# A change to a kernel

A Trainium2 kernel in raw Bass for eight cores. Each change is traced through the code before it is run; then its result is given, and at the end why.

## The inputs

From the reference program:

~~~python
kernel_name = 'mk_sandwich_d1_jaxref_1024_839b81'
~~~

The reference program's inputs, by name, type and shape, before any split over the cores:

~~~text
L0_attn_x: float32 [16, 2048, 1024]
L0_attn_z_q: float32 [1024, 1024]
L0_attn_b_q: float32 [1024]
L0_attn_z_k: float32 [1024, 1024]
L0_attn_b_k: float32 [1024]
L0_attn_w_v: float32 [1024, 1024]
L0_attn_b_v: float32 [1024]
L0_ffn_W_r: float32 [1024, 1024]
L0_ffn_W_k: float32 [1024, 1024]
L0_ffn_W_v: float32 [1024, 1024]
L0_ffn_mu_r: float32 [1024]
L0_ffn_mu_k: float32 [1024]
~~~

## The kernel

This version passes the check below. Parts that the changes do not touch are left out, as marked.

~~~python
import numpy as np
import concourse.bass as bass
import concourse.mybir as mybir
from concourse.bass_utils import run_bass_kernel_spmd
from contextlib import ExitStack
F32 = mybir.dt.float32
BF16 = mybir.dt.bfloat16
AF = mybir.ActivationFunctionType
ALU = mybir.AluOpType
D = 1024
SEQ = 2048
NSEQ = 2
NH = 16
NCH = 8
QB = 512
NQB = SEQ // QB
NKC = SEQ // 128
EPS = 1e-5
NPT = 6
HROW = 80
AHEAD = 1.6
SET_EXP_TANH = 0
SET_LN_EXP = 6
ENGINES = ("t", "v", "s", "g", "y")
class Prog:
    def __init__(self):
        self.ops = {e: [] for e in ENGINES}
        self.cnt = {}
        self.seen = {e: {} for e in ENGINES}
        self.now = 0.0
        self.busy = {e: 0.0 for e in ENGINES}
        self.eta = {}
    def emit(self, eng, fn, waits, sem, inc, d=0.1, lat=0.0):
        need = {}
        at = max(self.now, self.busy[eng])
        for tok in waits:
            if tok is None:
                continue
# ... lines 39 to 46 left out
        tok = None
# ... lines 48 to 53 left out
    def till(self, *toks):
        return max([0.0] + [self.eta.get(t, 0.0) + 0.05 - self.now
                            for t in toks if t is not None])
class Merge:
    def __init__(self, p):
        self.p = p
        self.live = []
        self.n = 0
    def add(self, gen, delay=0.0):
        self.n += 1
        self.live.append([self.p.now + delay, self.n, gen])
    def run(self, until):
        while not until():
            best = min(self.live, key=lambda x: (x[0], x[1]))
            self.p.now = max(self.p.now, best[0])
            try:
                dt = next(best[2])
                best[0] = self.p.now + max(dt, 0.0)
                self.n += 1
                best[1] = self.n
            except StopIteration:
                self.live.remove(best)
                if not self.live:
                    return
def build_nc():
# ... lines 79 to 81 left out
    x_in = nc.dram_tensor("x", [NSEQ, SEQ, D], F32, kind="ExternalInput").ap()
    w_in = {n: nc.dram_tensor(n, [D, D], F32, kind="ExternalInput").ap()
            for n in ["zq", "zk", "wvT", "wrT", "wkT", "wfT"]}
    pp_in = {n: nc.dram_tensor(n, [128, NCH], F32, kind="ExternalInput").ap()
             for n in ["bq", "bk", "mur", "muk"]}
    bv_in = nc.dram_tensor("bv", [128, D], F32, kind="ExternalInput").ap()
    ones_in = nc.dram_tensor("ones", [128, 128], F32,
                             kind="ExternalInput").ap()
    ident_in = nc.dram_tensor("ident", [128, 128], F32,
                              kind="ExternalInput").ap()
    out_d = nc.dram_tensor("out", [NSEQ, SEQ, D], F32,
                           kind="ExternalOutput").ap()
    s_q = [nc.dram_tensor("s_q%d" % s, [NCH, 128, SEQ], BF16,
                          kind="Internal").ap() for s in range(NSEQ)]
    s_k = [nc.dram_tensor("s_k%d" % s, [NCH, 128, SEQ], BF16,
                          kind="Internal").ap() for s in range(NSEQ)]
    s_v = [nc.dram_tensor("s_v%d" % s, [NCH, 128, NKC * 130], BF16,
                          kind="Internal").ap() for s in range(NSEQ)]
    s_att = [nc.dram_tensor("s_att%d" % s, [SEQ, D], BF16,
                            kind="Internal").ap() for s in range(NSEQ)]
    def sb(name, free, dtype, stack=es):
        return stack.enter_context(nc.sbuf_tensor(name, [128, free], dtype))
    w_sb = [sb("w%d" % i, NCH * D, BF16) for i in range(3)]
# ... lines 105 to 110 left out
    SM = {n: i for i, n in enumerate(
# ... lines 112 to 114 left out
    def smcol(name, i=None):
        j = SM[name]
        a = smc[:, j * NCH:(j + 1) * NCH]
        return a if i is None else a[:, i:i + 1]
    C_LNHALF, C_MHALF = 0, 4
    ksl = [sb("ksl%d" % i, SEQ, BF16) for i in range(2)]
    qsl = [sb("qsl%d" % i, QB, BF16) for i in range(2)]
    vsl = [sb("vsl%d" % i, NKC * 130 + 64, BF16) for i in range(2)]
    pt = [sb("pt%d" % i, 1024, BF16) for i in range(NPT)]
    af = [sb("af%d" % i, QB, BF16) for i in range(4)]
    attn_tm = sb("attn_tm", 4 * NH * HROW, BF16)
    rc = sb("rc", 4 * NH, F32)
    att_st = [sb("att_st%d" % i, D, BF16) for i in range(2)]
    psc = [es.enter_context(nc.psum_tensor("psc%d" % i, [128, 1024], F32))
           for i in range(2)]
    p_att = [es.enter_context(nc.psum_tensor("p_att%d" % i, [128, 512], F32))
             for i in range(2)]
    p_fil = [es.enter_context(nc.psum_tensor("p_fil%d" % i, [128, 512], F32))
# ... lines 133 to 136 left out
    bank_free = [None] * 8
    ring = {"n": 8, "at": 0}
    bank_busy = [False] * 8
    bank_at = [0] * 8
    def take_bank():
        idle = [i for i in range(ring["n"]) if not bank_busy[i]]
        if not idle:
            return None
        i = min(idle, key=lambda k: bank_at[k])
        bank_busy[i] = True
        return i
    def give_bank(i, tok):
        ring["at"] += 1
        bank_at[i] = ring["at"]
        bank_busy[i] = False
        bank_free[i] = tok
    sems = {}
    def T(fn, waits=(), inc=0, d=0.217):
        return p.emit("t", fn, waits, "t", inc, d)
    def V(fn, waits=(), d=0.7):
        return p.emit("v", fn, waits, "v", 1, d)
    def S(fn, waits=(), d=0.65):
        return p.emit("s", fn, waits, "s", 1, d)
    def G(fn, waits=(), d=0.7):
        return p.emit("g", fn, waits, "g", 1, d)
    def dma(queue, fn, sem, waits=(), lat=3.0, d=None):
        return p.emit(queue, fn, waits, "d_" + sem, 16,
                      d or (0.5 if queue == "y" else 0.9), lat)
    alone = {"act": True}
    def on_act(ds, dv):
        return alone["act"] and p.busy["s"] + ds < p.busy["v"] + dv
    def pe_ready(ahead=0.25):
        return p.busy["t"] - p.now - ahead
    act_set = {"now": None}
    def need_set(k):
        if act_set["now"] != k:
            act_set["now"] = k
            p.emit("s", lambda s, k=k: s.add_instruction(
                mybir.InstLoadActFuncSet(
                    name=nc.get_next_instruction_name(), act_func_set_id=k,
                    ins=[], outs=[])), (), None, 0)
    def load_w(slot, name, waits=()):
        return dma("g", lambda g: g.dma_start(
            out=w_sb[slot][:].rearrange("p (c d) -> p c d", c=NCH),
            in_=w_in[name].rearrange("(c p) d -> p c d", p=128)),
            "w%d" % slot, waits, 30.0)
    def wchunk(slot, ci, lo, hi):
        return w_sb[slot][:, ci * D + lo:ci * D + hi]
    need_set(SET_LN_EXP)
    tk_c = [dma("g", lambda g: g.dma_start(out=ident_bf[:], in_=ident_in),
                "c0"),
            dma("g", lambda g: g.dma_start(out=ones_bf[:], in_=ones_in),
                "c1")]
    W = {}
    for n in ["bq", "bk", "mur", "muk"]:
        tk_c.append(dma("y", lambda y, n=n: y.dma_start(
            out=smcol(n), in_=pp_in[n]), "c_" + n))
    tk_bv = dma("g", lambda g: g.dma_start(out=bv_row[:], in_=bv_in), "c2")
    tk_cst = V(lambda v: v.memset(cst[:, C_LNHALF:C_LNHALF + 1],
                                  float(np.log(0.5))))
    tk_cst = V(lambda v: v.memset(cst[:, C_MHALF:C_MHALF + 4], -0.5))
    tk_cst = V(lambda v: v.memset(ones_row[:], 1.0 / 128))
    for i in range(2):
        tk_vpad = V(lambda v, i=i: v.memset(
            vsl[i][:, NKC * 130:NKC * 130 + 64], 0.0))
    for i in range(4):
        tk_afpad = V(lambda v, i=i: v.memset(af[i][64:96, :], 0.0))
    es_a = ExitStack()
    xa = [sb("xa%d" % i, D, F32, es_a) for i in range(3)]
    xn_tm = [sb("xn_tm%d" % i, D, BF16, es_a) for i in range(2)]
    xn_fm = [sb("xn_fm%d" % i, NCH * QB, BF16, es_a) for i in range(4)]
# ... lines 208 to 211 left out
    lamb = [sb("lamb%d" % i, QB, F32, es_a) for i in range(4)]
    w8 = [sb("w8_%d" % i, NCH * QB, BF16, es_a) for i in range(3)]
    bh = [sb("bh%d" % i, NCH * QB // 2, BF16, es_a) for i in range(4)]
    a_sc = sb("a_sc", QB, F32, es_a)
    a_scb = [sb("a_scb%d" % i, QB, BF16, es_a) for i in range(2)]
    v_st = [sb("v_st%d" % i, NH * 65, BF16, es_a) for i in range(3)]
    for i in range(3):
        tk_vone = V(lambda v, i=i: v.memset(
            v_st[i][:].rearrange("p (h x) -> p h x", x=65)[:, :, 64:65],
            1.0))
    def first_weights():
        yield p.till(lnA["xtok"][2])
        for slot, n in enumerate(["zk", "wvT", "zq"]):
            W[n] = load_w(slot, n, [lnA["xtok"][2] if n == "zk" else None])
            yield p.till(W[n]) - 1.0
    def norm_setup(which):
        slot, b, zn = (0, "bk", "znk") if which == "k" else (2, "bq", "znq")
        cq, sq, tz, ns = (("cqk", "sqk", "tzk", "nsk") if which == "k"
                          else ("cqq", "sqq", "tzq", "nsq"))
        while ("zk" if which == "k" else "zq") not in W:
            yield 0.3
        wz = W["zk" if which == "k" else "zq"]
        yield p.till(wz)
        bi = take_bank()
        while bi is None:
            yield 0.2
            bi = take_bank()
        tok = A["w8_free"][2]
        for h in range(2):
            t0 = V(lambda v, h=h: v.tensor_mul(
                w8[2][:], w_sb[slot][:, h * 4 * D:(h + 1) * 4 * D],
                w_sb[slot][:, h * 4 * D:(h + 1) * 4 * D]), [wz, tok], 2.3)
            yield p.till(t0)
            for dc in range(NCH):
                for ci in range(4):
                    tok = T(lambda t, dc=dc, ci=ci, h=h: t.matmul(
                        banks[bi][:, h * NCH + dc:h * NCH + dc + 1],
                        w8[2][:, ci * D + dc * 128:ci * D + (dc + 1) * 128],
                        ones_bf[:, 0:1], start=(ci == 0), stop=(ci == 3),
                        skip_group_check=True), [t0, tk_c[1], bank_free[bi]],
                        1 if (ci == 3 and dc == NCH - 1) else 0, 0.06)
            yield p.till(tok)
        A["w8_free"][2] = tok
        tk0 = V(lambda v: v.tensor_copy(smcol("tmp1"),
                                        banks[bi][:, NCH:2 * NCH]),
                [tok, A.get("tmp")], 0.2)
        tk1 = V(lambda v: v.scalar_tensor_tensor(
            smcol(zn), banks[bi][:, 0:NCH], 1e-30, smcol("tmp1"),
            ALU.max, ALU.add), [tk0], 0.2)
        give_bank(bi, tk1)
        tk2 = S(lambda s: s.activation(smcol(zn), smcol(zn), AF.Ln), [tk1],
                0.2)
        tk3 = S(lambda s: s.activation(smcol(zn), smcol(zn), AF.Exp,
                                       scale=0.5), [tk2], 0.2)
        e0 = S(lambda s: s.activation(smcol("tmp0"), smcol(b), AF.Exp,
                                      scale=2.0), tk_c + [A.get("tmp")], 0.2)
        e1 = S(lambda s: s.activation(smcol("tmp1"), smcol(b), AF.Exp,
                                      scale=-2.0), tk_c + [tk1], 0.2)
        yield p.till(e1)
        tk4 = V(lambda v: v.tensor_scalar(smcol(zn), smcol(zn), 1e-15, None,
                                          ALU.max), [tk3], 0.2)
        V(lambda v: v.tensor_scalar(smcol(tz), smcol(zn), 2.0, None,
                                    ALU.mult), [tk4], 0.2)
        V(lambda v: v.tensor_scalar(smcol("m" + tz), smcol(zn), -2.0, None,
# ... lines 276 to 280 left out
        d2 = V(lambda v: v.tensor_add(smcol("tmp0"), smcol("tmp0"),
                                      smcol("tmp1")), [d0], 0.2)
        d3 = V(lambda v: v.tensor_scalar(smcol("tmp0"), smcol("tmp0"), 0.5,
                                         None, ALU.mult), [d2], 0.2)
        d4 = V(lambda v: v.reciprocal(smcol("tmp1"), smcol(zn)), [tk4, d2],
               0.2)
        d5 = V(lambda v: v.tensor_mul(smcol(cq), smcol("tmp0"),
                                      smcol("tmp1")), [d3, d4], 0.2)
        d6 = V(lambda v: v.reciprocal(smcol("tmp1"), smcol("tmp0")),
               [d3, d5], 0.2)
        d7 = V(lambda v: v.tensor_mul(smcol("tmp1"), smcol("tmp1"),
                                      smcol(zn)), [d6], 0.2)
        d8 = V(lambda v: v.scalar_tensor_tensor(
            smcol(ns), smcol("tmp1"), -1.0, smcol(sq), ALU.mult, ALU.mult),
            [d7, d1], 0.2)
        A["tmp"] = d8
        A["norm_" + which] = d8
    A = {"xn": {}, "xnf_free": [None] * 4, "lam": {}, "lam_free":
         [None] * 4, "w8_free": [None] * 3, "w8_i": 0, "w8_busy":
         [False] * 3, "tail": [], "v_free": [None] * 3, "bh_free":
         [None] * 4, "xa_free": [None] * 3, "xtm_free": [None, None],
         "st_i": 0, "kst": {}, "vst": {}, "qst": {}, "done": {},
         "sc_free": None, "sc_busy": False, "ev": {}, "v_busy": [False] * 3, "scb_free": [None, None], "dg_free": None,
         "a_mv_free": [None, None], "proj_done": {}, "used": {}, "tails": 0,
         "bh_busy": {0: False, 2: False}}
    lnA = {"xtok": {}}
    def load_xa(s, b, tt):
        n = (s * NQB + b) * 4 + tt
        i = n % 3
        lnA["xtok"][n] = dma("y", lambda y: y.dma_start(
            out=xa[i][:], in_=x_in[s, b * QB + tt * 128:
                                   b * QB + (tt + 1) * 128, :]),
            "xa%d" % i, [A["xa_free"][i]], 6.0)
    def a_ln(s, b, gap):
        par = b % 2
        mv, sm = a_mv[par], a_sm[par]
        base = (s * NQB + b) * 4
        tk_mv = []
        mvt = mv[:].rearrange("p (t k) -> p t k", k=2)
        for tt in range(4):
            n = base + tt
            if n not in lnA["xtok"]:
                load_xa(s, b, tt)
            yield p.till(lnA["xtok"][n])
            st = a_st[tt]
            tk = []
            for h in range(2):
                tk.append(V(lambda v, h=h, st=st, i=n % 3: v.bn_stats(
                    st[:, h * 6:(h + 1) * 6],
                    xa[i][:, h * 512:(h + 1) * 512]),
                    [lnA["xtok"][n]], 0.68))
                yield gap
            tk_mv.append(V(lambda v, st=st, tt=tt: v.bn_aggr(
                mv[:, tt * 2:tt * 2 + 2],
                st[:].rearrange("p (k x) -> p k x", x=6)),
                tk + [A["a_mv_free"][par]], 0.2))
            ve = V(lambda v, tt=tt: v.tensor_scalar(
                sm[:, tt:tt + 1], mv[:, tt * 2 + 1:tt * 2 + 2], EPS, None,
# ... lines 339 to 348 left out
            tk_n = V(lambda v, i=n % 3, j=j, tt=tt: v.tensor_scalar(
                xn_tm[j][:], xa[i][:], sm[:, 4 + tt:5 + tt],
                sm[:, 8 + tt:9 + tt], ALU.mult, ALU.add),
                [nm, A["xtm_free"][j]], 0.82)
            A["xa_free"][n % 3] = tk_n
            yield gap
            A["xtm_free"][j] = dma("y", lambda y, j=j, tt=tt:
                                   y.dma_start_transpose(
                xn_fm[b][:].rearrange("p (c t) -> p c t", c=NCH)
                [:, :, tt * 128:(tt + 1) * 128], xn_tm[j][:]),
                "xp%d" % j, [tk_n, A["xnf_free"][b]], 3.0, 1.3)
            A["xn"].setdefault((s, b), []).append(A["xtm_free"][j])
            n2 = n + 3
            if n2 < (s + 1) * NQB * 4:
                load_xa(s, (n2 // 4) % NQB, n2 % 4)
        r4 = sm[:, 4:8]
        u = sm[:, 12:16]
# ... lines 366 to 371 left out
        A["a_mv_free"][par] = l4
        yield p.till(A["dg_free"])
        ld = None
        for tt in range(4):
            ld = V(lambda v, tt=tt: v.tensor_scalar(
# ... lines 377 to 392 left out
        A["lam"][(s, b)] = tl
    def group(lhs, rhs, waits, late, extra=None):
        bi = take_bank()
        while bi is None:
            yield 0.1
            bi = take_bank()
        tok = None
        yield p.till(*waits, bank_free[bi])
        if extra:
            T(lambda t, bi=bi: t.matmul(
                banks[bi], extra[0], extra[1], start=True, stop=False,
                skip_group_check=True),
                list(waits) + [extra[2], tk_cst, bank_free[bi]])
        for ci in range(NCH):
            while p.busy["t"] > p.now + (AHEAD if late() else 0.25):
                yield pe_ready(AHEAD if late() else 0.25)
            tok = T(lambda t, ci=ci, bi=bi: t.matmul(
                banks[bi], lhs(ci), rhs(ci),
                start=(ci == 0 and not extra),
                stop=(ci == NCH - 1), skip_group_check=True),
                list(waits) + [bank_free[bi]], 1 if ci == NCH - 1 else 0)
            fill["n"] += 1
            yield 0.0
# ... lines 416 to 419 left out
        slot = 0 if which == "k" else 2
        cq, sq, ns = (("cqk", "sqk", "nsk") if which == "k"
                      else ("cqq", "sqq", "nsq"))
        wt = W["zk" if which == "k" else "zq"]
# ... lines 424 to 433 left out
        for dc in range(NCH):
# ... lines 435 to 442 left out
    def ball_evict(un, dc, bi, tok, cq, sq, ns):
# ... lines 444 to 451 left out
        if on_act(0.63, 0.41):
            un["tok"][dc] = S(lambda s_: s_.activation(
                w8[wi][:, dc * QB:(dc + 1) * QB],
                w8[wi][:, dc * QB:(dc + 1) * QB], AF.Identity,
                scale=smcol(cq, dc), bias=smcol(sq, dc)), [tu], 0.63)
        else:
            un["tok"][dc] = V(lambda v: v.tensor_scalar(
                w8[wi][:, dc * QB:(dc + 1) * QB],
                w8[wi][:, dc * QB:(dc + 1) * QB],
                smcol(cq, dc), smcol(sq, dc), ALU.mult, ALU.add),
                [tu], 0.41)
        A["ev"][(s, b)] = A["ev"].get((s, b), 0) + 1
        if A["ev"][(s, b)] == 2 * NCH:
            A["lam_free"][b] = tu
    def a_proj_v(s, b, late):
        xf = xn_fm[b][:].rearrange("p (c t) -> p c t", c=NCH)
        for tt in range(4):
            j = (b * 4 + tt) % 3
            tk = []
            while A["v_busy"][j]:
                yield 0.2
            A["v_busy"][j] = True
            for hf in range(2):
                for dt in group(
                        lambda ci, tt=tt: xf[:, ci:ci + 1, tt * 128:
                                             (tt + 1) * 128].squeeze(1),
                        lambda ci, hf=hf: wchunk(1, ci, hf * 512,
                                                 (hf + 1) * 512),
                        A["xn"][(s, b)] + [W["wvT"]], late,
                        (ones_row[:], bv_row[:, hf * 512:(hf + 1) * 512],
                         tk_bv) if s == 0 else None):
                    yield dt
                bi, tok = group_out.pop()
                M.add(v_evict(s, b * 4 + tt, j, hf, bi, tok, tk))
    def v_evict(s, kc, j, hf, bi, tok, tk):
        vv = v_st[j][:].rearrange("p (h x) -> p h x", x=65)
        yield p.till(tok)
        dst = vv[:, hf * 8:(hf + 1) * 8, 0:64]
        src = banks[bi].rearrange("p (h x) -> p h x", x=64)
        if s == 0 and on_act(0.6, 0.69):
            te = S(lambda s_: s_.activation(dst, src, AF.Identity),
                   [tok, A["v_free"][j], tk_vone], 0.6)
        elif s == 0:
            te = V(lambda v: v.tensor_copy(dst, src),
                   [tok, A["v_free"][j], tk_vone], 0.69)
        else:
            te = V(lambda v: v.tensor_tensor(
                dst, src, bv_row[:, hf * 512:(hf + 1) * 512].rearrange(
                    "p (h x) -> p h x", x=64), ALU.add),
                [tok, tk_bv, A["v_free"][j], tk_vone], 0.69)
        give_bank(bi, te)
        tk.append(te)
        if len(tk) < 2:
            return
        A["v_free"][j] = dma("g", lambda g: g.dma_start(
            out=s_v[s][:, :, kc * 130:(kc + 1) * 130].rearrange(
                "a p x -> p a x"),
            in_=v_st[j][:].rearrange("p (a x) -> p a x", x=130)),
            "vst%d" % j, tk, 8.0)
        A["vst"][(s, j)] = A["v_free"][j]
        A["v_n"] = A.get("v_n", 0) + 1
        A["v_busy"][j] = False
    def a_proj(units, late, gap):
        for which, s, b in units:
            while len(A["xn"].get((s, b), ())) < 4 or (
                    which != "v" and (s, b) not in A["lam"]):
                yield gap
            while {"k": "zk", "v": "wvT", "q": "zq"}[which] not in W:
                yield 0.3
            if which == "v":
                gen = a_proj_v(s, b, late)
            else:
                gen = a_proj_ball(s, b, which, late)
            for dt in gen:
                yield dt
            A["used"].setdefault((s, b), set()).add(which)
            if len(A["used"][(s, b)]) == 3:
                A["xnf_free"][b] = ("t", p.cnt["t"])
                A["proj_done"][(s, b)] = True
            if s == 1 and b == NQB - 1:
                slot = {"k": 0, "v": 1, "q": 2}[which]
                n = ["wkT", "wrT", "wfT"][slot]
                W[n] = load_w(slot, n, [("t", p.cnt["t"])])
    def a_lns(s, gap):
        for b in range(NQB):
            while s > 0 and ((s - 1, b) not in A["proj_done"] or
                             A["ev"][(s - 1, b)] < 2 * NCH):
                yield 0.5
            for d in a_ln(s, b, gap):
                yield d
    tail_at = [0.0]
    def act_slot(ahead, every):
        while p.now < tail_at[0] or p.busy["s"] > p.now + ahead[0]:
            yield max(tail_at[0] - p.now, p.busy["s"] - p.now - ahead[0],
                      0.05)
        tail_at[0] = p.now + every[0]
    def a_tail_half(un, h, ahead, every):
        which, wi = un["which"], un["wi"]
        wt = w8[wi]
        tz = "tzk" if which == "k" else "tzq"
        HB = NCH * QB // 2
        hb = bh[un["bh"] + h]
        a = wt[:, h * HB:(h + 1) * HB]
        while any(h * 4 + k not in un["tok"] for k in range(4)):
            yield 0.5
        tin = [un["tok"][h * 4 + k] for k in range(4)]
# ... lines 558 to 606 left out
    def a_tail(un, ahead, every):
        s, b, which, wi = un["s"], un["b"], un["which"], un["wi"]
        wt = w8[wi]
# ... lines 610 to 618 left out
        tok = None
        for dc in range(NCH):
# ... lines 621 to 632 left out
        yield p.till(tok)
        while A["sc_busy"]:
            yield 0.2
        A["sc_busy"] = True
        sc, scb = a_sc, a_scb[wi % 2]
        q1 = S(lambda s_, bi=bi: s_.activation(
            sc[:], banks[bi], AF.Ln, scale=0.25, bias=1.0),
            [tok, A["sc_free"]])
        give_bank(bi, q1)
        yield p.till(q1)
# ... lines 643 to 648 left out
        q4 = S(lambda s_: s_.activation(
            scb[:], sc[:], AF.Exp, scale=-1.0,
            bias=cst[:, C_LNHALF:C_LNHALF + 1]),
            [q3, tk_cst, A["scb_free"][wi % 2]])
        A["sc_free"] = q4
        yield p.till(q4)
        w3 = wt[:].rearrange("p (c t) -> p c t", c=NCH)
        fin = V(lambda v: v.tensor_tensor(
            w3, w3, scb[:].unsqueeze(1).broadcast_to([128, NCH, QB]),
            ALU.mult), [q4], 2.3)
        A["scb_free"][wi % 2] = fin
        A["sc_busy"] = False
        dst = s_k[s] if which == "k" else s_q[s]
        A["w8_free"][wi] = dma("g", lambda g: g.dma_start(
            out=dst[:, :, b * QB:(b + 1) * QB].rearrange("c p t -> p c t"),
            in_=w3), "w8_%d" % wi, [fin], 7.0)
        A[which + "st"][(s, b)] = A["w8_free"][wi]
        A["w8_busy"][wi] = False
        A["bh_busy"][un["bh"]] = False
        A["done"][(s, b, which)] = True
    def a_tails(n, ahead, every):
        while n:
            base = 2 * (A["tails"] % 2)
            if not A["tail"] or A["bh_busy"][base]:
                yield 0.5
                continue
            un = A["tail"].pop(0)
            un["bh"], un["tw"] = base, []
            A["bh_busy"][base] = True
            A["tails"] += 1
            n -= 1
            M.add(a_tail_half(un, 0, ahead, every))
            M.add(a_tail_half(un, 1, ahead, every))
            M.add(a_tail(un, ahead, every))
            yield 0.5
    B = {"exp": {}, "pv": {}, "pvg": {}, "g": 0, "qk": {}, "evac": {}, "ld": {},
         "tr": {}, "attn_free": None, "att_store": {}, "blk": {},
         "ast_free": [None, None], "af_free": [None] * 4, "pairs": 0}
    def pair_of(i):
        return i // 32, (i // 8) % 4, i % 8
    def emit_loads(i):
        s, qb, pr = pair_of(i)
        sl = i % 2
        vw = [A["vst"][(s, j)] for j in range(3)]
        if i == 0:
            tk = [first_keys(b) for b in range(NQB - 1)]
        else:
            kw = [A["kst"][(s, b)] for b in range(NQB)]
            tk = [dma("y", lambda y: y.dma_start(
                out=ksl[sl][:], in_=s_k[s][pr, :, :]), "ksl%d" % sl,
                kw + [B["qk"].get(i - 2)])] * NQB
        tq = dma("y", lambda y: y.dma_start(
            out=qsl[sl][:], in_=s_q[s][pr, :, qb * QB:(qb + 1) * QB]),
            "qsl%d" % sl, [A["qst"][(s, qb)], B["qk"].get(i - 2)])
        tv = dma("y", lambda y: y.dma_start(
            out=vsl[sl][:, 0:NKC * 130], in_=s_v[s][pr, :, :]),
            "vsl%d" % sl, vw + [B["pv"].get(i - 2), tk_vpad])
        B["ld"][i] = (tk, tq, tv)
    def first_keys(b):
        return dma("y", lambda y: y.dma_start(
            out=ksl[0][:, b * QB:(b + 1) * QB],
            in_=s_k[0][0, :, b * QB:(b + 1) * QB]), "kfirst%d" % b,
            [A["kst"][(0, b)]])
    def ready(i):
        s, qb, pr = pair_of(i)
        return ((s, qb, "q") in A["done"] and (
            i == 0 or all((s, b, "k") in A["done"] for b in range(NQB))))
    def emit_qk(g):
        i, c = divmod(g, 16)
        sl = i % 2
        reg = psc[g % 2]
        tk, tq, _ = B["ld"][i]
        wt = [tk[c // 4], tq, B["exp"].get(g - 2)]
        if g < 2:
            wt += [bank_free[2 + 2 * (g % 2)], bank_free[3 + 2 * (g % 2)]]
        T(lambda t: t.matmul(
            reg[:, 0:512], ksl[sl][0:64, c * 128:(c + 1) * 128],
            qsl[sl][0:64, :], start=True, stop=True,
            skip_group_check=True), wt, 0, 0.2)
        tok = T(lambda t: t.matmul(
            reg[:, 512:1024], ksl[sl][64:128, c * 128:(c + 1) * 128],
            qsl[sl][64:128, :], start=True, stop=True,
            skip_group_check=True), (), 1, 0.21)
        B["qkg"] = tok
        B["q"][g] = tok
        if c == 15:
            B["qk"][i] = tok
    B["q"] = {}
    def emit_exp(g):
        B["exp"][g] = S(lambda s: s.activation(
            pt[g % NPT][:], psc[g % 2][:], AF.Exp, scale=0.125),
            [B["q"][g], B["pvg"].get(g - NPT)], 1.03)
    def emit_pv(g):
        i, c = divmod(g, 16)
        sl = i % 2
        wt = [B["exp"][g], B["ld"][i][2]]
        if c == 0:
            wt += B["evac"].get(i - 1, [bank_free[6], bank_free[7]])
        po = pt[g % NPT]
        T(lambda t: t.matmul(
            p_att[0][:, :], vsl[sl][:, c * 130:c * 130 + 128],
            po[:, 0:512], start=(c == 0), stop=(c == 15),
            skip_group_check=True), wt)
        tok = T(lambda t: t.matmul(
            p_att[1][:, :], vsl[sl][:, c * 130 + 65:c * 130 + 193],
            po[:, 512:1024], start=(c == 0), stop=(c == 15),
            skip_group_check=True), (), 1)
        B["pvg"][g] = tok
        if c == 15:
            B["pv"][i] = tok
    PVPOS = [3 + 0.8 * c for c in range(16)]
    def attention():
        emit_loads(0)
        emit_qk(0)
        emit_qk(1)
        for i in range(64):
            s, qb, pr = pair_of(i)
            done = 0
            for c in range(16):
                g = i * 16 + c
                B["g"] = g
                emit_exp(g)
                if c == 2 and i + 1 < 64:
                    while not ready(i + 1):
                        yield 0.2
                    emit_loads(i + 1)
                if i == 0 and c == 9:
                    while (0, 3, "k") not in A["done"]:
                        yield 0.2
                    B["ld"][0][0].append(first_keys(3))
                while c >= 3 and i and i - 1 not in B["evac"]:
                    yield 0.1
                while done < 16 and PVPOS[done] <= c + 1e-6:
                    emit_pv(i * 16 + done)
                    done += 1
                yield p.till(B["exp"][g]) - 0.2
                if g + 2 < 64 * 16:
                    emit_qk(g + 2)
                yield 0.0
            M.add(pair_out(i))
            B["pairs"] = i + 1
    def pair_out(i):
        s, qb, pr = pair_of(i)
        yield p.till(B["pv"][i])
        ev = []
        tt3 = attn_tm[:].rearrange("p (t h x) -> p t h x", t=4, h=NH)
        for h in range(2):
            k = (i % 2) * 2 + h
            a = af[k]
            ev.append(V(lambda v, h=h, a=a: v.tensor_copy(
                a[0:65, :], p_att[h][0:65, :]),
                [B["pv"][i], B["af_free"][k], tk_afpad], 0.68))
        B["evac"][i] = ev
        while pr == 0 and qb + s > 0 and ((s, qb - 1) if qb else
                                          (s - 1, NQB - 1)) \
                not in B["att_store"]:
            yield 0.2
        for h in range(2):
            k = (i % 2) * 2 + h
            head = pr * 2 + h
            B["af_free"][k] = dma(
                "y", lambda y, a=af[k], head=head: y.dma_start_transpose(
                    tt3[:, :, head:head + 1, :].squeeze(2), a[0:HROW, :]),
                "af%d" % k,
                [ev[h], B["attn_free"] if pr == 0 else None], 2.5, 1.2)
        if pr == 7:
            B["blk"][(s, qb)] = list(B["af_free"])
            M.add(b_norm(s, qb))
    def b_norm(s, qb):
        yield p.till(*B["blk"][(s, qb)])
        tt3 = attn_tm[:].rearrange("p (t h x) -> p t h x", t=4, h=NH)
        t1 = V(lambda v: v.reciprocal(
            rc[:].rearrange("p (t h) -> p t h", t=4),
            tt3[:, :, :, 64:65].squeeze(3)),
            B["blk"][(s, qb)] + [B["attn_free"]], 0.56)
        for tt in range(4):
            j = tt % 2
# ... lines 826 to 831 left out
            B["attn_free"] = tn
            B["ast_free"][j] = dma("g", lambda g, tt=tt, j=j: g.dma_start(
                out=s_att[s][qb * QB + tt * 128:qb * QB + (tt + 1) * 128,
                             :], in_=att_st[j][:]), "ast%d" % j, [tn], 4.0)
            yield p.till(B["ast_free"][1 - j])
        B["att_store"][(s, qb)] = list(B["ast_free"])
    C = {}
    def c_alloc():
# ... lines 840 to 866 left out
        c["c1"] = {}
    def rstd(dst, ve, mv, eps, waits):
        t1 = V(lambda v: v.tensor_scalar(
            ve, mv[:].rearrange("p (t k) -> p t k", k=2)[:, :, 1:2]
            .squeeze(2), eps, None, ALU.add), waits, 0.17)
        return G(lambda g: g.tensor_tensor(
            dst, ve, cst[:, C_MHALF:C_MHALF + 4], ALU.pow), [t1])
    def stats(src, st, mv, tt, waits):
        tk = []
        for h in range(2):
            tk.append(V(lambda v, h=h: v.bn_stats(
                st[:, h * 6:(h + 1) * 6], src[:, h * 512:(h + 1) * 512]),
                waits, 0.69))
        return V(lambda v: v.bn_aggr(
            mv[:, tt * 2:tt * 2 + 2],
            st[:].rearrange("p (k x) -> p k x", x=6)), tk, 0.21)
    def c_first(n, s, b):
        while (s, b) not in B["att_store"]:
            yield 0.5
        x1 = [C["x1"][(n % 3) * 4 + tt] for tt in range(4)]
        ld = []
# ... lines 888 to 899 left out
        tk = []
# ... lines 901 to 910 left out
        tk = []
# ... lines 912 to 953 left out
        C["c1"][n] = tx
    def mixed(dst, mu, n, waits):
        xf = C["xf"][:].rearrange("p (c t) -> p c t", c=NCH)
        cur = xf[:, :, 16:528]
        td = None
        for h in range(2):
            hs = slice(h * 4, h * 4 + 4)
            td = V(lambda v, hs=hs: v.tensor_sub(
                dst[:, hs, :], xf[:, hs, 15:527], cur[:, hs, :]),
                C["c1"][n] + [C["halo"]] + waits, 1.22)
            yield p.till(td)
        te = None
        for ci in range(NCH):
# ... lines 967 to 1018 left out
    def gate(bi, tok, j, hf, got):
        yield p.till(tok)
        while C["t_busy"][j][hf]:
            yield 0.2
        C["t_busy"][j][hf] = True
        need_set(SET_EXP_TANH)
        got["t"] = S(lambda s: s.activation(
            C["t"][j][:, hf * 512:(hf + 1) * 512], banks[bi], AF.Tanh,
            scale=0.5), [tok, C["t_free"][j][hf]], 0.6)
        give_bank(bi, got["t"])
# ... lines 1029 to 1045 left out
    def c_second(n, s, b, late):
        while n not in C["mixk"]:
# ... lines 1048 to 1052 left out
        for dc in range(NCH):
# ... lines 1054 to 1062 left out
        while n not in C["mixr"]:
            yield 0.2
        tk4 = []
        for tt in range(4):
# ... lines 1067 to 1070 left out
            for hf in range(2):
# ... lines 1072 to 1094 left out
                M.add(gated(bi, tok, tt, j, hf, got, tg, tk4,
                            lambda t4, tt: c_last(n, s, b, t4, tt)))
    def c_last(n, s, b, tk, tt):
        sm = C["sm"][n % 3]
        k = (n % 3) * 4 + tt
# ... lines 1100 to 1103 left out
        nm, c2 = sm[:, 28 + tt:29 + tt], sm[:, 20 + tt:21 + tt]
        t0 = V(lambda v: v.tensor_scalar(ve, mv[:, 1:2], 4 * EPS, None,
                                         ALU.add), [tk], 0.16)
        r4 = G(lambda g: g.tensor_tensor(
            rs, ve, cst[:, C_MHALF:C_MHALF + 1], ALU.pow), [t0])
        yield p.till(r4)
        t1 = V(lambda v: v.scalar_tensor_tensor(
# ... lines 1111 to 1113 left out
        if on_act(1.06, 0.75):
            t3 = S(lambda s_: s_.activation(x1[:], x1[:], AF.Identity,
                                            bias=nm), [t2], 1.06)
        else:
            t3 = V(lambda v: v.tensor_scalar(x1[:], x1[:], nm, None,
                                             ALU.add), [t2], 0.75)
# ... lines 1120 to 1122 left out
        C["g_free"][tt] = t4
        C["x1_free"][k] = dma("g", lambda g: g.dma_start(
            out=out_d[s, r0:r0 + 128, :], in_=x1[:]), "out%d" % k, [t4], 4.0)
        C["out_n"] = C.get("out_n", 0) + 1
        if C["out_n"] % 4 == 0:
            C["fin_%d" % n] = True
    order_c = [(s, b) for s in range(NSEQ) for b in range(NQB)]
    def c_firsts():
        for n, (s, b) in enumerate(order_c):
            while n >= 3 and "fin_%d" % (n - 3) not in C:
                yield 0.5
            for dt in c_first(n, s, b):
                yield dt
    def c_seconds(late):
        for n, (s, b) in enumerate(order_c):
            for dt in c_second(n, s, b, late):
                yield dt
    M = Merge(p)
    for src, dst in [("mur", "murm1"), ("muk", "mukm1")]:
        V(lambda v, src=src, dst=dst: v.tensor_scalar(
            smcol(dst), smcol(src), -1.0, 1.0, ALU.mult, ALU.add), tk_c, 0.2)
    ahead, every = [3.0], [0.0]
    for tt in range(3):
        load_xa(0, 0, tt)
    M.add(first_weights())
    M.add(norm_setup("k"))
    M.add(a_lns(0, 0.2))
    M.add(a_proj([("k", 0, 0), ("v", 0, 0), ("k", 0, 1), ("v", 0, 1),
                  ("q", 0, 0), ("k", 0, 2), ("v", 0, 2), ("v", 0, 3),
                  ("k", 0, 3)], lambda: True, 0.5))
    M.add(norm_setup("q"))
    M.add(a_tails(5, ahead, every))
    M.run(lambda: len(A["done"]) >= 4 and "k" in A["used"].get((0, 3), ())
          and A["v_n"] == 16 and not any(bank_busy[2:]))
    ring["n"] = 2
    alone["act"] = False
    ahead[0], every[0] = 0.7, 4.4
    fill["n"] = 0
    M.add(attention())
    M.add(a_lns(1, 0.5))
    units = [("q", 0, b) for b in range(1, NQB)]
    for b in range(NQB):
        units += [("k", 1, b), ("v", 1, b), ("q", 1, b)]
    M.add(a_proj(units, lambda: fill["n"] < 960 * B["g"] / 400, 0.5))
    M.add(a_tails(11, ahead, every))
    M.run(lambda: len(A["done"]) == 16)
    now = list(p.cnt.items())
    for e in ("v", "y", "g"):
        p.emit(e, None, now, None, 0)
    es_a.close()
    c_alloc()
    g0 = B["g"]
    fill["n"] = 0
    M.add(c_firsts())
    M.add(c_mixes())
    M.add(c_seconds(lambda: B["pairs"] == 64 or fill["n"] < 1200 *
                    (B["g"] - g0) / (1023 - g0)))
    M.run(lambda: 63 in B["evac"])
    ring["n"] = 8
    alone["act"] = True
    for i in range(2):
        bank_free[2 + i] = bank_free[4 + i] = B["exp"][1023]
        bank_free[6 + i] = B["evac"][63][i]
    M.run(lambda: False)
    out_toks = [(n, v) for n, v in p.cnt.items() if n.startswith("d_out")]
    p.emit("g", None, out_toks, None, 0)
    p.emit("g", None, [(n, v) for n, v in p.cnt.items()
                       if n.startswith("d_")], None, 0)
    for n in p.cnt:
        sems[n] = es.enter_context(nc.semaphore("sem_" + n))
    with nc.Block() as block, \
            nc.allow_low_precision(
                reason="bf16 intermediates; validated vs tolerance"):
        def replay(name, eng):
            for ws, fn, sem, inc in p.ops[name]:
                ws = list(ws)
                if fn is None:
                    for n, val in ws:
                        eng.wait_ge(sems[n], val)
                    continue
                for n, val in ws[:-1]:
                    eng.wait_ge(sems[n], val)
                if ws and name == "t":
                    eng.wait_ge(sems[ws[-1][0]], ws[-1][1])
                    ws = []
# ... lines 1208 to 1215 left out
        def _(t):
            replay("t", t)
        @block.vector
        def _(v):
            replay("v", v)
        @block.scalar
        def _(s):
            replay("s", s)
        @block.sync
        def _(y):
            replay("y", y)
        @block.gpsimd
        def _(g):
            replay("g", g)
# ... lines 1230 to 1234 left out
    def pp(v):
        return np.ascontiguousarray(
            np.asarray(v, f32).reshape(NCH, 128).T)
# ... lines 1238 to 1255 left out
    for core in range(8):
# ... lines 1257 to 1263 left out
~~~

## The check

Each version is built for the chip and then run in the instruction-level simulator with its race detector on. The run must end, and the outputs must be finite and agree with the reference within bounds. A version can fail by a data race, a semaphore race, a deadlock, NaN or inf, wrong values, a read of memory that it has not written, or a refusal by the build. The simulator fills memory that was never written with NaN and refuses most reads of bytes that still belong to an earlier tile.

## Change 1, to the kernel above

~~~diff
--- before.py
+++ after.py
@@ -179,7 +179,7 @@
         return dma("g", lambda g: g.dma_start(
             out=w_sb[slot][:].rearrange("p (c d) -> p c d", c=NCH),
             in_=w_in[name].rearrange("(c p) d -> p c d", p=128)),
-            "w%d" % slot, waits, 30.0)
+            "w%d" % slot, waits, 33.0)
     def wchunk(slot, ci, lo, hi):
         return w_sb[slot][:, ci * D + lo:ci * D + hi]
     need_set(SET_LN_EXP)
@@ -236,22 +236,24 @@
         while bi is None:
             yield 0.2
             bi = take_bank()
-        tok = A["w8_free"][2]
+        tok = A["pt_free"]
         for h in range(2):
-            t0 = V(lambda v, h=h: v.tensor_mul(
-                w8[2][:], w_sb[slot][:, h * 4 * D:(h + 1) * 4 * D],
-                w_sb[slot][:, h * 4 * D:(h + 1) * 4 * D]), [wz, tok], 2.3)
+            t0 = None
+            for ci in range(4):
+                wc = w_sb[slot][:, (h * 4 + ci) * D:(h * 4 + ci + 1) * D]
+                t0 = V(lambda v, wc=wc, ci=ci: v.tensor_mul(
+                    pt[ci][:], wc, wc), [wz, tok], 0.62)
             yield p.till(t0)
             for dc in range(NCH):
                 for ci in range(4):
                     tok = T(lambda t, dc=dc, ci=ci, h=h: t.matmul(
                         banks[bi][:, h * NCH + dc:h * NCH + dc + 1],
-                        w8[2][:, ci * D + dc * 128:ci * D + (dc + 1) * 128],
+                        pt[ci][:, dc * 128:(dc + 1) * 128],
                         ones_bf[:, 0:1], start=(ci == 0), stop=(ci == 3),
                         skip_group_check=True), [t0, tk_c[1], bank_free[bi]],
                         1 if (ci == 3 and dc == NCH - 1) else 0, 0.06)
             yield p.till(tok)
-        A["w8_free"][2] = tok
+        A["pt_free"] = tok
         tk0 = V(lambda v: v.tensor_copy(smcol("tmp1"),
                                         banks[bi][:, NCH:2 * NCH]),
                 [tok, A.get("tmp")], 0.2)
@@ -299,18 +301,20 @@
          [None] * 4, "w8_free": [None] * 3, "w8_i": 0, "w8_busy":
          [False] * 3, "tail": [], "v_free": [None] * 3, "bh_free":
          [None] * 4, "xa_free": [None] * 3, "xtm_free": [None, None],
-         "st_i": 0, "kst": {}, "vst": {}, "qst": {}, "done": {},
-         "sc_free": None, "sc_busy": False, "ev": {}, "v_busy": [False] * 3, "scb_free": [None, None], "dg_free": None,
+         "st_i": 0, "kst": {}, "vst": {}, "vblk": {}, "qst": {}, "done": {},
+         "sc_free": None, "sc_busy": False, "pt_free": None, "ev": {}, "v_busy": [False] * 3, "scb_free": [None, None], "dg_free": None,
          "a_mv_free": [None, None], "proj_done": {}, "used": {}, "tails": 0,
          "bh_busy": {0: False, 2: False}}
-    lnA = {"xtok": {}}
+    lnA = {"xtok": {}, "at": 0.0}
     def load_xa(s, b, tt):
         n = (s * NQB + b) * 4 + tt
         i = n % 3
+        at = max(p.now, lnA["at"], p.till(A["xa_free"][i]) + p.now)
+        lnA["at"] = at + (6.0 if p.now < 110 else 3.0)
         lnA["xtok"][n] = dma("y", lambda y: y.dma_start(
             out=xa[i][:], in_=x_in[s, b * QB + tt * 128:
                                    b * QB + (tt + 1) * 128, :]),
-            "xa%d" % i, [A["xa_free"][i]], 6.0)
+            "xa%d" % i, [A["xa_free"][i]], lnA["at"] - p.now + 1.0)
     def a_ln(s, b, gap):
         par = b % 2
         mv, sm = a_mv[par], a_sm[par]
@@ -508,9 +512,10 @@
                 "a p x -> p a x"),
             in_=v_st[j][:].rearrange("p (a x) -> p a x", x=130)),
             "vst%d" % j, tk, 8.0)
-        A["vst"][(s, j)] = A["v_free"][j]
-        A["v_n"] = A.get("v_n", 0) + 1
         A["v_busy"][j] = False
+        if kc % 4 == 3:
+            A["vblk"][(s, kc // 4)] = list(A["v_free"])
+            A["vst"][s] = list(A["v_free"])
     def a_proj(units, late, gap):
         for which, s, b in units:
             while len(A["xn"].get((s, b), ())) < 4 or (
@@ -689,30 +694,39 @@
     def emit_loads(i):
         s, qb, pr = pair_of(i)
         sl = i % 2
-        vw = [A["vst"][(s, j)] for j in range(3)]
-        if i == 0:
-            tk = [first_keys(b) for b in range(NQB - 1)]
-        else:
-            kw = [A["kst"][(s, b)] for b in range(NQB)]
-            tk = [dma("y", lambda y: y.dma_start(
-                out=ksl[sl][:], in_=s_k[s][pr, :, :]), "ksl%d" % sl,
-                kw + [B["qk"].get(i - 2)])] * NQB
         tq = dma("y", lambda y: y.dma_start(
             out=qsl[sl][:], in_=s_q[s][pr, :, qb * QB:(qb + 1) * QB]),
             "qsl%d" % sl, [A["qst"][(s, qb)], B["qk"].get(i - 2)])
+        if i == 0:
+            B["ld"][i] = ({}, tq, {})
+            return
+        kw = [A["kst"][(s, b)] for b in range(NQB)]
+        tk = dma("y", lambda y: y.dma_start(
+            out=ksl[sl][:], in_=s_k[s][pr, :, :]), "ksl%d" % sl,
+            kw + [B["qk"].get(i - 2)])
         tv = dma("y", lambda y: y.dma_start(
             out=vsl[sl][:, 0:NKC * 130], in_=s_v[s][pr, :, :]),
-            "vsl%d" % sl, vw + [B["pv"].get(i - 2), tk_vpad])
-        B["ld"][i] = (tk, tq, tv)
-    def first_keys(b):
-        return dma("y", lambda y: y.dma_start(
-            out=ksl[0][:, b * QB:(b + 1) * QB],
-            in_=s_k[0][0, :, b * QB:(b + 1) * QB]), "kfirst%d" % b,
-            [A["kst"][(0, b)]])
+            "vsl%d" % sl, A["vst"][s] + [B["pv"].get(i - 2), tk_vpad])
+        B["ld"][i] = (dict.fromkeys(range(NQB), tk), tq,
+                      dict.fromkeys(range(NQB), tv))
+    def first_pair():
+        for b in range(NQB):
+            while (0, b, "k") not in A["done"]:
+                yield 0.2
+            B["ld"][0][0][b] = dma("y", lambda y, b=b: y.dma_start(
+                out=ksl[0][:, b * QB:(b + 1) * QB],
+                in_=s_k[0][0, :, b * QB:(b + 1) * QB]), "kfirst%d" % b,
+                [A["kst"][(0, b)]])
+            while (0, b) not in A["vblk"]:
+                yield 0.2
+            B["ld"][0][2][b] = dma("y", lambda y, b=b: y.dma_start(
+                out=vsl[0][:, b * 520:(b + 1) * 520],
+                in_=s_v[0][0, :, b * 520:(b + 1) * 520]), "vfirst%d" % b,
+                A["vblk"][(0, b)] + [tk_vpad])
     def ready(i):
         s, qb, pr = pair_of(i)
-        return ((s, qb, "q") in A["done"] and (
-            i == 0 or all((s, b, "k") in A["done"] for b in range(NQB))))
+        return ((s, qb, "q") in A["done"] and (s, NQB - 1) in A["vblk"] and
+                all((s, b, "k") in A["done"] for b in range(NQB)))
     def emit_qk(g):
         i, c = divmod(g, 16)
         sl = i % 2
@@ -737,11 +751,11 @@
     def emit_exp(g):
         B["exp"][g] = S(lambda s: s.activation(
             pt[g % NPT][:], psc[g % 2][:], AF.Exp, scale=0.125),
-            [B["q"][g], B["pvg"].get(g - NPT)], 1.03)
+            [B["q"][g], B["pvg"].get(g - NPT, A["pt_free"])], 1.03)
     def emit_pv(g):
         i, c = divmod(g, 16)
         sl = i % 2
-        wt = [B["exp"][g], B["ld"][i][2]]
+        wt = [B["exp"][g], B["ld"][i][2][c // 4]]
         if c == 0:
             wt += B["evac"].get(i - 1, [bank_free[6], bank_free[7]])
         po = pt[g % NPT]
@@ -759,6 +773,9 @@
     PVPOS = [3 + 0.8 * c for c in range(16)]
     def attention():
         emit_loads(0)
+        M.add(first_pair())
+        while 0 not in B["ld"][0][0]:
+            yield 0.2
         emit_qk(0)
         emit_qk(1)
         for i in range(64):
@@ -772,10 +789,10 @@
                     while not ready(i + 1):
                         yield 0.2
                     emit_loads(i + 1)
-                if i == 0 and c == 9:
-                    while (0, 3, "k") not in A["done"]:
-                        yield 0.2
-                    B["ld"][0][0].append(first_keys(3))
+                while i == 0 and min(c + 2, 15) // 4 not in B["ld"][0][0]:
+                    yield 0.2
+                while i == 0 and c // 4 not in B["ld"][0][2]:
+                    yield 0.2
                 while c >= 3 and i and i - 1 not in B["evac"]:
                     yield 0.1
                 while done < 16 and PVPOS[done] <= c + 1e-6:
@@ -1147,14 +1164,15 @@
     M.add(first_weights())
     M.add(norm_setup("k"))
     M.add(a_lns(0, 0.2))
-    M.add(a_proj([("k", 0, 0), ("v", 0, 0), ("k", 0, 1), ("v", 0, 1),
-                  ("q", 0, 0), ("k", 0, 2), ("v", 0, 2), ("v", 0, 3),
-                  ("k", 0, 3)], lambda: True, 0.5))
+    M.add(a_proj([("k", 0, 0), ("k", 0, 1), ("v", 0, 0), ("v", 0, 1),
+                  ("k", 0, 2), ("q", 0, 0), ("k", 0, 3), ("v", 0, 2),
+                  ("v", 0, 3)], lambda: True, 0.5))
     M.add(norm_setup("q"))
     M.add(a_tails(5, ahead, every))
-    M.run(lambda: len(A["done"]) >= 4 and "k" in A["used"].get((0, 3), ())
-          and A["v_n"] == 16 and not any(bank_busy[2:]))
+    M.run(lambda: (0, 2, "k") in A["done"] and (0, 0, "q") in A["done"]
+          and "k" in A["used"].get((0, 3), ()))
     ring["n"] = 2
+    M.run(lambda: not any(bank_busy[2:]))
     alone["act"] = False
     ahead[0], every[0] = 0.7, 4.4
     fill["n"] = 0
~~~

### Trace

1. Hunks in order.
- `load_w`: modelled latency 30.0 to 33.0.
- `norm_setup`: squares go to `pt[0..3]` (1024 bf16 columns each), not `w8[2]`; the token becomes `A["pt_free"]`.
- State: adds `vblk`, `pt_free`, `lnA["at"]`; `load_xa` gets a new modelled latency.
- `v_evict`: at `kc % 4 == 3` it snapshots `A["v_free"]` into `vblk` and `vst[s]`; `v_n` goes.
- `emit_loads`, `first_pair`, `ready`: pair 0's keys and values load in four pieces, on semaphores `kfirst%d` and `vfirst%d`.
- `emit_exp`: falls back to `A["pt_free"]`.
- `emit_pv`: waits `B["ld"][i][2][c // 4]`.
- `attention`: emission gates per piece.
- Driver: unit order, earlier end of the first run, a second run until banks 2 to 7 are idle.

2. Latencies. The numbers in `load_w` and `load_xa` feed `p.eta` and steer emission order. The waits in `[A["xa_free"][i]]` are unchanged, so every later hazard still has its token. This closes as a schedule change only.

3. Squares in `pt`. Do the four `tensor_mul` writes stay clear of their readers? For h=0 each waits `[wz, tok]` with `tok = A["pt_free"]`, which is None for the first user. The matmuls wait `t0`, the fourth write; all four increment "v" by 1 on a FIFO engine, so that count covers the first three. For h=1 `tok` is the last matmul of h=0, the one with inc 1, and matmuls complete in program order. Each `ci` chunk of 1024 columns in `w_sb` maps to `pt[ci]`, and `dc*128:(dc+1)*128` ends at 1024. Operands are bf16 SBUF. Closed by `[wz, tok]` and `A["pt_free"] = tok`.

4. Does the first exponential overwrite squares still being read? For g=0..5, `g - NPT` is negative, so `.get` yields `A["pt_free"]`. Attention starts only after `(0, 0, "q") in A["done"]`. The lines linking that to `norm_q` are partly left out; the printed `norm_setup("q")` sets `pt_free` before it publishes `A["norm_q"]`. Nothing printed shows a fault.

5. Does `vblk` cover four stores? Slots are j = kc % 3. At kc=3, `v_free` holds kc=3 in slot 0, kc=1 in slot 1, kc=2 in slot 2. kc=0 used slot 0 earlier, and kc=3's evictions wait `A["v_free"][j]`, so the second count, 32, includes it. At kc=7 the tokens are 6, 7, 5, with 4 behind 7. At kc=15 they are 15, 13, 14, with 12 behind 15. Evictions wake at the matmul's eta, which rises with kc, so a later one does not overtake. The snapshot is complete.

6. Emission gates for keys. `emit_qk(0)` and `emit_qk(1)` use piece 0, gated by `while 0 not in B["ld"][0][0]`. At c=2, `min(c + 2, 15) // 4` is 1, and `emit_qk(4)` uses piece 1. At c=10 it is 3, for chunk 12. At c=14 chunk 16 belongs to pair 1, whose dict was built at c=2. A key chunk is columns `c*128` to `(c+1)*128`; chunk 3 ends at 512, the edge of piece 0. Keys are exact.

7. Emission gates for values. Piece b fills `vsl[0][:, b*520:(b+1)*520]`, four chunks of 130. `emit_pv(g)` waits piece `c // 4`. Are its operands inside that piece? The head-0 operand is `c * 130:c * 130 + 128`; for c=3 that is 390 to 518, inside 520. The head-1 operand is `c * 130 + 65:c * 130 + 193`; for c=3 that is 455 to 583. Columns 520 to 582 belong to piece 1, written by `vfirst1`. The 64 columns past 2080 exist for this overhang at c=15; at c=3, 7 and 11 the overhang falls in the next piece.

8. Is `vfirst1` ordered before that read anyway? PVPOS[3] is 3 + 2.4 = 5.4, so pv(3) is emitted at c=6. There `while i == 0 and c // 4 not in B["ld"][0][2]` requires key 1, so the DMA has been emitted in Python by then. Emission adds no semaphore wait. pv(3) waits `B["exp"][3]` and `vfirst0`. Earlier on the tensor queue, pv(0) to pv(2) wait the same piece; qk(4) to qk(7) wait `kfirst1`, issued before `vfirst1`. qk(8), which waits `kfirst2`, follows pv(3) in the c=6 trip.

9. Could some other later DMA of the sync queue carry the order? Tensor matmuls may wait transposes queued after `vfirst1`, but the Trainium skill, on the DMA page, says completion is not FIFO per issuing engine and that only a DMA's own full semaphore count says its data landed. No printed wait on `d_vfirst1` precedes pv(3); the first is pv(4)'s. So tensor reads of `vsl[0]` columns 520 to 582 and the DMA's write of them are unordered. The same holds for pv(7), which reads 975 to 1102 across 1040, and for pv(11), 1495 to 1622 across 1560. Before the change one `tv` filled all 2080 columns and every pv waited it.

10. What do those bytes feed? They produce partitions 65 and up of `p_att[1]`, and `pair_out` copies only `p_att[h][0:65, :]`. So stale or NaN bytes would not reach an output. The unordered access itself remains. An unwritten read would need the DMA to be late; `vfirst1` is issued after block 1 is stored while attention waits at c=2 for all keys and values, so it has probably landed.

11. Emission deadlock: `ready(1)` holds attention at c=2 until `(0, 3)` is in `vblk` and all keys are done. Those come from `a_proj` and `a_tails`, still live with banks 0 and 1, so the loop advances. Each wait names a token already emitted.

12. Banks: the second `M.run(lambda: not any(bank_busy[2:]))` precedes `M.add(attention())`, and qk(0), qk(1), pv(0) wait `bank_free[2]` to `[7]`. Two `a_proj` generators can then overlap; `v_busy` and `take_bank` separate their buffers. The end of `group` is left out.

13. Weighing: the overhanging head-1 value operand at c=3, 7 and 11 reads a piece whose semaphore nobody on the tensor queue has awaited, on every schedule. A race detector should report the DMA write against the tensor read first; an unwritten read is possible but timing-dependent. The forecast is a data race.

Verdict before the run: it fails with a data race (chance of passing: 6 in 100).

### Result

The version failed with a data race.

~~~text
RaceCondition: Single-core race (core 0)
READ(vsl0) without proper synchronization with prior op WRITE(vsl0) that updates sem_d_vfirst3 to 16, but this READ only waited on sem_d_vfirst3 >= 0. The prior op is SDMA packets on HWDGE queue of SP (qSPDynamicHW) engines 0,1,2,3,4,5,6,7,8,9,10,11,12,13,14,15 (#54 on engine 0).
Prior Instruction I-12878 :  SP DMACopy out=[dt.bfloat16@vsl0_set+1560:[[2144, 128], [1, 520]]] in=[dt.bfloat16@s_v0_set+1560:[[2080, 128], [1, 520]]] queue=qSPDynamicHW mode=Copy oob_is_err=True cce_op=AluOpType.bypass single_packet=False ant_dge_precooked=True  update:S[sem_d_vfirst3]+=16
Current Instruction I-1143 :  PE Matmult out=[dt.float32@p_att1_set:[[512, 128], [1, 512]]] in=[dt.bfloat16@pt5_set+512:[[1024, 128], [1, 512]], dt.bfloat16@vsl0_set+1495:[[2144, 128], [1, 128]]] start_tensor_calc=False stop_tensor_calc=False tile_size=(128, 128) tile_position=(0, 0)  update:S[sem_t]++1
~~~

## Trying a fix

Steps 7 to 9 found it. The read at 1495 is 11 * 130 + 65, the head-1 operand of pv(11), with pt5 (11 % 6); the write at 1560, length 520, is value piece 3, counted by d_vfirst3. pv(3) and pv(7) slip likewise.

~~~diff
--- before.py
+++ after.py
@@ -756,5 +756,5 @@
         i, c = divmod(g, 16)
         sl = i % 2
-        wt = [B["exp"][g], B["ld"][i][2][c // 4]]
+        wt = [B["exp"][g], B["ld"][i][2][min(c + 1, 15) // 4]]
         if c == 0:
             wt += B["evac"].get(i - 1, [bank_free[6], bank_free[7]])
~~~

pv(3), pv(7) and pv(11) now wait for pieces 1, 2 and 3; pv(0), pv(4) and pv(8) keep the earlier waits on the same queue. Those three are emitted at c = 6, 9 and 12, where the existing gate already requires that piece's key, so no KeyError. The awaited DMA is emitted earlier, so no new cycle is expected. The remaining risk is a second fault hidden in the reordered schedule or left-out lines. Chance of passing: 87 in 100.

The patched version passed the check.

The run confirms that the patched waits pass the check; no chip run was made. The patch cures the fault with a real wait: pv(3), pv(7) and pv(11) give up starting before the next value piece lands. No run tested pv(3) or pv(7) alone. Narrowing the head-1 operand to its 65 used columns is another place to mend (not run), since `pair_out` copies only `[0:65, :]`.

## Why change 1 failed

The race detector's rule decides: a read and a write of the same bytes must be ordered, even where the result is discarded. Before the change the single `tv` load gave that order, since every pv waited for all 2080 columns. After it, pv(11) had waited for value pieces 0 to 2 alone and read 63 columns of piece 3.

On a chip the outputs would likely survive, because the late columns feed only partitions that `pair_out` does not copy. The code thus makes this the checker's objection (not run).

The trace in hindsight. The forecast was right, and step 7's overhang sum decided it.

Step 9 is false in "only a DMA's own full semaphore count says its data landed": the Trainium skill's DMA page says an increment lands after every earlier write from that SDMA engine, so a later DMA's full count can cover an earlier one of the same queue when it uses all the same engines.

Step 9's conclusion that pv(3) and pv(7) are unordered as well, and "slip likewise" in the fix, are therefore unproved: that no earlier wait names a piece's own semaphore does not rule out another order. The failing run reports the pair at c=11 alone; a later SP transfer awaited by the tensor queue may have ordered the other two. The patched version mends all three at once, so its pass does not tell them apart.

Step 4 rested partly on left-out lines. Step 10's discarded partitions recount correctly.

To carry over. When one load is split into pieces with separate semaphores, compute each reader's full column range, including overhang whose results are discarded, and check that it is ordered after every piece it touches, by its own wait, by an earlier wait on its queue or by a wait that implies one.
